# A change to a kernel

A Trainium2 kernel in Tile. Each change is traced through the code before it is run; then its result is given, and at the end why.

## The inputs

From the reference program:

~~~python
kernel_name = 'mk_gnn_resnorm_d1_gnn_r16_4ca5b6'
~~~

The reference program's inputs, by name, type and shape:

~~~text
x: float32 [3125, 768]
src: int32 [53125]
dst: int32 [53125]
edge_type_3: int32 [53125]
L0_gnn_W1: float32 [3, 768, 768]
L0_gnn_q1: float32 [768, 4]
L0_gnn_k1: float32 [768, 4]
L0_gnn_b1: float32 [768]
L0_gnn_W2: float32 [3, 768, 768]
L0_gnn_q2: float32 [768, 1]
L0_gnn_k2: float32 [768, 1]
L0_gnn_b2: float32 [768]
~~~

## The kernel

This version passes the check below. Parts that the changes do not touch are left out, as marked.

~~~python
from contextlib import ExitStack
import concourse.bass as bass
import concourse.tile as tile
from concourse import mybir
from concourse._compat import with_exitstack
from concourse.masks import make_identity
F32 = mybir.dt.float32
F32R = mybir.dt.float32r
F16 = mybir.dt.float16
BF = mybir.dt.bfloat16
I32 = mybir.dt.int32
AF = mybir.ActivationFunctionType
# ... lines 13 to 17 left out
P = 128
# ... lines 19 to 26 left out
SL = 17
# ... lines 28 to 42 left out
):
# ... lines 44 to 47 left out
    NB = (N + P - 1) // P
# ... lines 49 to 52 left out
    H1 = l1["H"]
# ... lines 54 to 62 left out
    V, S, G, T = nc.vector, nc.scalar, nc.gpsimd, nc.tensor
    OOB = float(1 << 20)
    dram = ctx.enter_context(tc.tile_pool(name="fdram", bufs=1, space=DRAM))
    keep = ctx.enter_context(tc.tile_pool(name="keep", bufs=1))
# ... lines 67 to 77 left out
    row = keep.tile([P, P], F32, name="frow")
    G.iota(row, pattern=[[1, P]], base=0, channel_multiplier=0, allow_small_or_imprecise_dtypes=True)
# ... lines 80 to 97 left out
    dl = keep.tile([P, NB, SL + 1], F32, name="fdl")
    rel = keep.tile([P, NB, SL], F32, name="rel")
    pall = keep.tile([P, NB, SL, H1], F32, name="pall")
# ... lines 101 to 110 left out
    class Buffers:
# ... lines 112 to 116 left out
        def __getitem__(self, key):
            t = share[self.at[key]]
            return t if key[0] == "row" else t[:, :D]
# ... lines 120 to 137 left out
    def prepare(work, bank, wide, half):
# ... lines 139 to 157 left out
        V.tensor_scalar(dB, di, BIG, None, op0=ALU.mult)
# ... lines 159 to 165 left out
        V.scalar_tensor_tensor(rx, si, float(R), ti, op0=ALU.mult, op1=ALU.add)
# ... lines 167 to 189 left out
        V.tensor_tensor(junk, dB, win[:, P:ET + P], op=ALU.is_equal)
# ... lines 191 to 211 left out
    def split_parts(work, pts, w, name="t"):
        parts = []
        for i, pt in enumerate(pts):
            H, L = (work.tile([P, 2, w if name != "t" else 2 * P], F32R, name=f"{name}{s}{i}",
                              bufs=2 if name == "t" else 1) for s in "HL")
            S.copy(H[:, :, :w], pt[:, :, :w])
# ... lines 218 to 228 left out
    def weights_kq(buf, work, psum, bank, wk, kqs, wH, wL, nodes, more):
# ... lines 230 to 239 left out
        def turn(m):
            raw = [buf["W", 2 * m + c] for c in range(2)]
            pts = transposes(psum, raw)
            for c in range(2):
                i = 2 * m + c
                S.copy(wH[:, i, :D], raw[c])
# ... lines 246 to 248 left out
        def product(m, parts):
# ... lines 250 to 253 left out
            S.copy(sm[:16], pk[:16, :2 * P])
# ... lines 255 to 277 left out
    def nodes_kq(buf, pre, work, psum, bank, wk, kqs, wH, wL, qq, more, edges_ready):
# ... lines 279 to 289 left out
        def product(m, parts):
# ... lines 291 to 294 left out
            S.copy(sm[:48, :w], pk[:48])
            return sm
        def place(m, sm):
# ... lines 298 to 304 left out
            S.copy(g[:, :nb], pb[:, :48 * nb].rearrange("p (c k) -> p c k", c=nb))
# ... lines 306 to 314 left out
        def first(i):
            g, i = divmod(i, 3)
            r, c = divmod(g, 2)
            if i == 0 and c == 0:
                buf.want("row", r)
# ... lines 320 to 328 left out
            o = buf["row", r]
            if c == 0:
                G.memset(o.rearrange("p (h f) -> p h f", h=H1)[:, :, F1:CW], 1.0)
            S.copy(o.rearrange("p (h f) -> p h f", h=H1)[:, 2 * c:2 * c + 2, :F1],
                   po.pop(g)[:, :HALF].rearrange("p (h f) -> p h f", h=2))
            if c == 1:
                nc.scalar.dma_start(tab1[:P * R, :].rearrange("(p r) f -> p r f", r=R)[:, r, :], o)
                buf.free("row", r)
# ... lines 337 to 367 left out
    def slot(k):
        return divmod(k - SLF + SL, SL) if k >= SLF else (0, k)
# ... lines 370 to 387 left out
    def at(t, rw, off, ap, s):
        c = t[rw:rw + 1, bass.ds(s + (FRONT + off), 1)]
# ... lines 390 to 419 left out
    def phase1(pre, work, psum, wH, wL, qq):
# ... lines 421 to 439 left out
        def a_index2(b):
            pT = st[b]["pi"]
            c = SL + 1
            V.tensor_scalar(dl[:, b, :], pT[:, c:2 * c], 1.0 / BIG, n_all[:, b:b + 1], op0=ALU.mult,
                            op1=ALU.subtract)
            inv = work.tile([P, SL], F32, name="inv", bufs=2)
            V.tensor_scalar(inv, dl[:, b, :SL], float(P), OOB, op0=ALU.is_ge, op1=ALU.mult)
# ... lines 447 to 453 left out
        def a_next(b):
            s = st[b]
            pT = s["pi"]
            T.matmul(pT[:, 64:65], ident[0:1, 0:1].to_broadcast([1, P]), dl[0:1, b, slots(b):slots(b) + 1],
# ... lines 458 to 464 left out
            V.tensor_scalar(junk, dl[:, b, :SL], own, 0.0, op0=ALU.is_lt, op1=ALU.add, accum_out=s["cnt"])
# ... lines 466 to 487 left out
        def a_q(b):
            s = st[b]
            V.tensor_scalar(s["sT"], s["sT"], cols[:, b:b + 1], None, op0=ALU.is_equal)
            s["oh"] = work.tile([P, SL, R * 3], F32, name="oh", bufs=2)
            V.tensor_tensor(s["oh"], rel[:, b, :, None].to_broadcast([P, SL, R * 3]),
                            rel3.rearrange("p r s -> p (r s)")[:, None, :].to_broadcast([P, SL, R * 3]),
                            op=ALU.is_equal)
# ... lines 495 to 503 left out
        def a_q3(b):
# ... lines 505 to 509 left out
            for c in range(2):
                n = min(hs, SL - c * hs)
                V.tensor_tensor(tq[:, c * hs:c * hs + n],
                                pq[:, c, :n * nq].rearrange("p (j h k) -> p j h k", j=n, h=H1),
                                s["oh"][:, c * hs:c * hs + n, None, :].to_broadcast([P, n, H1, R * 3]), op=ALU.mult)
            s["qe"] = work.tile([P, SL, H1], F32, name="qe", bufs=2)
            V.tensor_reduce(s["qe"], tq, AX.X, ALU.add)
        def a_alpha(b):
# ... lines 518 to 521 left out
            V.scalar_tensor_tensor(s["al"][:, 1:SL + 1, :], a, NEG_SLOPE, a, op0=ALU.mult, op1=ALU.max)
# ... lines 523 to 529 left out
        def a_scan(b):
# ... lines 531 to 538 left out
            S.activation(s["e"], s["e"], AF.Exp)
# ... lines 540 to 542 left out
        def a_put(b):
            V.tensor_copy(pall[:, b].rearrange("p j h -> p (j h)"), st.pop(b)["pa"][:, 3 * P:3 * P + H1 * SL])
# ... lines 545 to 556 left out
        def d_split(b):
            xr, p3 = st.pop(("x", b))
            xT = xt[b].rearrange("p s (c t) n -> p s c (t n)", c=2)
            S.copy(xT[:, 0], p3)
# ... lines 561 to 580 left out
        def d_row(b, r, c):
# ... lines 582 to 586 left out
            S.copy(to, po[:, :HALF].rearrange("p (h f) -> p h f", h=2))
# ... lines 588 to 601 left out
        def w_split(i):
            w = w2.pop(i)
            hl = work.tile([P, 2, D], F32R, name="w2hl", bufs=1)
            S.copy(hl[:, 0, :], w)
            V.tensor_sub(hl[:, 1, :], w, hl[:, 0, :].bitcast(F32))
            for s in range(2):
                j = work.tile([P, D], BF, name="w2j", bufs=1)
                V.scalar_tensor_tensor(j, w, 1.0, kq2[:, s, :], op0=ALU.mult, op1=ALU.mult,
                                       accum_out=wkq2[:, i, s:s + 1])
            nc.sync.dma_start(w2_d[i * P:(i + 1) * P, :].rearrange("p (s f) -> p s f", s=2), hl.bitcast(F32))
        a_index(0)
        a_index2(0)
        for j in range(SLF):
            a_gather(0, j)
        a_next(0)
        a_next2(0)
        a_load(pre, 1)
        q1s = work.tile([P, NB, H1 * R, 3], BF, name="q1s", bufs=1)
        split3([q1s[:, :, :, i] for i in range(3)], qq.rearrange("p b h r -> p b (h r)"), work, [P, NB, H1 * R])
        nc.sync.dma_start(q1_d[:NP, :].rearrange("(b p) k -> p b k", p=P), q1s.rearrange("p b k s -> p b (k s)"))
        nc.sync.dma_start(q1_d[NP:, :], als[0].rearrange("p j h -> p (j h)")[:, :H1 * R * 3 // 2].bitcast(BF))
        d_turn(1)
        d_split(1)
        x_load(pre, 2)
        for b in range(2):
            a_load2(work, b)
        def a_gathers(b):
            for j in range(slots(b)):
                a_gather(b, j)
        def a_loads(b):
            a_load(pre, b)
        def a_loads2(b):
            a_load2(work, b)
        def x_next(b):
            x_load(pre, b)
        GB = NB - 4
        groups = [(b, r, c) for b in range(1, GB) for r in range(R) for c in range(2)]
        groups += [(b, r, c) for r in range(R) for b in range(GB, NB) for c in range(2)]
        ev = {}
        chain = ((-6, a_index), (-6, a_index2), (-5, a_gathers), (-5, a_next), (-4, a_next2))
        for b in range(1, NB):
            for d, f in chain:
                ev.setdefault(6 * b + d + (b == 1), []).append((f, b))
        steps = ((-10, a_loads), (-9, a_loads2), (1, a_q), (2, a_q2),
                 (2, a_window), (3, a_q3), (4, a_alpha), (5, a_max), (6, a_scan), (7, a_back), (8, a_put))
        for b in reversed(range(NB)):
            for d, f in steps:
                d += 2 * (d >= 4 and b < 8) + (b == 2 and d == -10)
                if 6 * b + d >= 0:
                    ev.setdefault(6 * b + d, []).append((f, b))
        ev[6 * NB - 10].append((lambda b: a_last(), 0))
        for b in range(2, GB + 1):
            for d, f, o in ((-8, d_turn, 0), (-7, d_split, 0), (-7, x_next, 1)):
                ev.setdefault(6 * b + d, []).append((f, b + o))
        for n in range(max(ev) + 1):
            for f, b in ev.get(n, ()):
                f(b)
            b, i = divmod(n, 6)
            if n == 2:
                nc.sync.dma_start(share[3][:, :D], x[:P, :])
            if n == 8:
                V.tensor_add(share[4][:, :D], share[3][:, :D], b2r)
                nc.sync.dma_start(xb_d[:P, :], share[4][:, :D])
            m = n - 6 * (GB - 1)
            if m in (1, 3, 5):
                d_turn(GB + 1 + m // 2)
                d_split(GB + 1 + m // 2)
                if m < 5:
                    x_load(pre, GB + 2 + m // 2)
            if m in (9, 17):
                w2s = second_weights(m // 16, wH, wL)
            if 9 <= m < 25:
                next(w2s, None)
            if 2 <= b < 2 + R * DT:
                if i == 0:
                    w_load(b - 2)
                if i == 2:
                    w_split(b - 2)
            if n < len(groups):
                d_group(n, *groups[n])
# ... lines 682 to 687 stand in the diff
        gs = share
        NG = len(gs)
        rows = [work.tile([P, RW], F32, name=f"r2_{i}", bufs=1) for i in range(3)]
        for t in rows:
            V.memset(t[:, D + 2:D + 3], 1.0)
            V.memset(t[:, D + 3:], 0.0)
        st = {}
        blk = {}
        order = range(NB)
        ends2 = ends
        def gather(k):
# ... lines 699 to 713 stand in the diff
            for h in range(H1):
                c = slice(h * CW, (h + 1) * CW)
                S.activation(H[:, c], g[:, c], AF.Copy, scale=pall[:, b, j, h:h + 1])
            sel = work.tile([P, P], F32R, name="sel", bufs=4)
            (V if k % 3 == 0 else G).tensor_scalar(sel, row, dl[:, b, j:j + 1], None, op0=ALU.is_equal)
            st[k] = [sel, H]
        def low(k):
            if whole(k):
                return
            b, j = slot(k)
            g = gs[k % NG]
            H = st[k][1]
            L = work.tile([P, RW], F32R, name="L", bufs=3)
            for h in range(H1):
                c = slice(h * CW, (h + 1) * CW)
                V.scalar_tensor_tensor(L[:, c], g[:, c], pall[:, b, j, h:h + 1], H[:, c].bitcast(F32),
                                       op0=ALU.mult, op1=ALU.subtract)
            st[k].append(L)
        def sums(k):
            b, j = slot(k)
            if j == 0:
                blk[b] = {"acc": psum.tile([P, 2, 512], F32, name="acc", bufs=2)}
            acc = blk[b]["acc"]
            if whole(k):
                sel = st.pop(k)
                for h in range(H1):
                    c = slice(h % 2 * CW, (h % 2 + 1) * CW)
                    T.matmul(acc[:, h // 2, c], sel[:, h], gs[k % NG][:, h * CW:(h + 1) * CW], start=False,
                             stop=(k in ends2), skip_group_check=True)
                return
            sel, H, L = st.pop(k)
            for i, a in enumerate((H, L)):
                for c in range(2):
                    T.matmul(acc[:, c, :HW], sel, a[:, c * HW:(c + 1) * HW], start=(j == 0 and i == 0),
                             stop=(k in ends2 and i == 1), skip_group_check=True)
        def e_y(b):
            s = blk[b]
            acc = s["acc"][:, :, :HW].rearrange("p c (h f) -> p c h f", h=2)
            rz = work.tile([P, 2, 2], F32, name="rz", bufs=2)
            V.tensor_scalar(rz, acc[:, :, :, F1], EPS, None, op0=ALU.add)
            V.reciprocal(rz, rz)
            y = s["y"] = work.tile([P, D], F32, name="y", bufs=1)
            for h in range(H1):
                f = slice(h * F1, (h + 1) * F1)
                V.scalar_tensor_tensor(y[:, f], acc[:, h // 2, h % 2, :F1], rz[:, h // 2, h % 2:h % 2 + 1],
                                       bias1[:, f], op0=ALU.mult, op1=ALU.add)
        def e_x(b):
            s = blk[b]
            s["ey"] = work.tile([P, D], F32, name="ey", bufs=1)
            S.activation(s["ey"], s["y"], AF.Exp)
        def e_h(b):
            s = blk[b]
            V.tensor_scalar(s["ey"], s["ey"], 1.0, -1.0, op0=ALU.min, op1=ALU.add)
            V.scalar_tensor_tensor(s["ey"], s["y"], 0.0, s["ey"], op0=ALU.max, op1=ALU.add)
        def e_t(b):
            s = blk[b]
            pt = psum.tile([P, 2, 512], F32, name="pt", bufs=1)
            s["hT"] = work.tile([P, 2, DT, P], F32R, name="hT", bufs=2)
            for t in range(DT):
                T.transpose(pt[:, t // 3, (t % 3) * P:(t % 3 + 1) * P], s["ey"][:, t * P:(t + 1) * P], ident)
            s["pt"] = pt
        def e_s(b):
            s = blk[b]
            p3 = s["pt"][:, :, :3 * P]
            hT = s["hT"].rearrange("p s (c t) n -> p s c (t n)", c=2)
            S.copy(hT[:, 0], p3)
        def e_s2(b):
            s = blk[b]
            p3 = s["pt"][:, :, :3 * P]
            hT = s["hT"].rearrange("p s (c t) n -> p s c (t n)", c=2)
            V.tensor_sub(hT[:, 1], p3, hT[:, 0].bitcast(F32))
        def d_part(b, r, c, i):
            s = blk[b]
            if i == 0:
                s["po", r, c] = psum.tile([P, 512], F32, name="po", bufs=2)
            po, hT = s["po", r, c], s["hT"]
            wd = HW if c == 0 else HALF
            sl = slice(c * HW, c * HW + wd)
            for t in (2 * i, 2 * i + 1):
                for n, (k, w) in enumerate(((0, wH), (0, wL), (1, wH))):
                    T.matmul(po[:, :wd], hT[:, k, t, :], w[:, r * DT + t, sl], start=(t == 0 and n == 0),
                             stop=(t == DT - 1 and n == 2))
        def d_row(b, r, c):
# ... lines 797 to 800 left out
            S.copy(o[:, c * HW:c * HW + wd], po[:, :wd])
# ... lines 802 to 850 left out
    def phase3(work, psum):
# ... lines 852 to 865 left out
        def gather(k):
            b, j = slot(k)
# ... lines 868 to 883 left out
        def a_spread2(b, i):
            s = blk[b]
            bc, n = s["bc", i]
            S.copy(s["sT"][:, 4 * i * P:4 * i * P + n], bc[:, :n])
        def a_q(b):
            s = blk[b]
            V.tensor_scalar(s["sT"], s["sT"], cols[:, b:b + 1], None, op0=ALU.is_equal)
            s["oh"] = work.tile([P, SL, R * 3], F32, name="oh", bufs=2)
            V.tensor_tensor(s["oh"], rel[:, b, :, None].to_broadcast([P, SL, R * 3]),
                            rel3.rearrange("p r s -> p (r s)")[:, None, :].to_broadcast([P, SL, R * 3]),
                            op=ALU.is_equal)
# ... lines 895 to 907 left out
        def a_alpha(b):
# ... lines 909 to 919 left out
            V.scalar_tensor_tensor(al[:, 1:SL + 1], a, NEG_SLOPE, a, op0=ALU.mult, op1=ALU.max)
# ... lines 921 to 934 left out
        def a_exp(b):
            e = blk[b]["e"]
            S.activation(e, e, AF.Exp)
# ... lines 938 to 940 left out
        def a_put(b):
# ... lines 942 to 945 left out
            V.tensor_scalar(s["np"], s["pa"][:, 3 * P:3 * P + SL], -1.0, None, op0=ALU.mult)
        def whole(k):
            return k % 3 == 0 if late(k) else k * WHOLE[0] % WHOLE[1] < WHOLE[0]
        def late(k):
            return k >= NK - SL
        def high(k):
            b, j = slot(k)
            g = gs[:, k % NG, :]
            p = blk[b]["p"][:, j:j + 1]
            if whole(k):
                sel = work.tile([P, P], F32, name="selp", bufs=4)
                S.activation(sel, row, AF.Abs, bias=dl[:, b, j:j + 1], scale=-1.0)
                S.activation(sel, sel, AF.Relu, bias=p, scale=blk[b]["np"][:, j:j + 1])
                st[k] = [sel, g]
                return
            H = work.tile([P, RW], F32R, name="H", bufs=4)
            S.activation(H, g, AF.Copy, scale=p)
            sel = work.tile([P, P], F32R, name="sel", bufs=4)
            (G if late(k) else V).tensor_scalar(sel, row, dl[:, b, j:j + 1], None, op0=ALU.is_equal)
            st[k] = [sel, H]
        def low(k):
            if whole(k):
                return
            b, j = slot(k)
            g = gs[:, k % NG, :]
            L = work.tile([P, RW], F32R, name="L", bufs=3)
            V.scalar_tensor_tensor(L, g, blk[b]["p"][:, j:j + 1], st[k][1].bitcast(F32), op0=ALU.mult, op1=ALU.subtract)
            st[k].append(L)
        def sums(k):
            b, j = slot(k)
            sel, *parts = st.pop(k)
# ... lines 977 to 979 left out
            for i, a in enumerate(parts):
                for c in range(2):
                    T.matmul(acc[:, c, :HW], sel, a[:, c * HW:(c + 1) * HW], start=(j == 0 and i == 0),
                             stop=(k in ends and i == len(parts) - 1))
        def e_y(b):
# ... lines 985 to 991 left out
            V.scalar_tensor_tensor(yc, acc[:, :, :HALF], rz, yc, op0=ALU.mult, op1=ALU.add)
# ... lines 993 to 1002 left out
        def e_sd(b):
            sd = blk[b]["sd"]
            S.activation(sd, sd, AF.Sqrt)
        def e_low(b):
# ... lines 1007 to 1010 left out
            V.scalar_tensor_tensor(s["low"], s["mv"][:, 0:1], -1.0, sd, op0=ALU.mult, op1=ALU.mult)
        def e_out(b):
            s = blk[b]
            y = s["y"]
            S.activation(y, y, AF.Identity, bias=s["low"], scale=s["sd"])
# ... lines 1016 to 1055 left out
    with tc.manual_schedule():
        with tc.tile_pool(name="share", bufs=1) as pool:
            share = [pool.tile([P, RW], F32, name=f"share{i}") for i in range(9)]
            two = pall.rearrange("p b j h -> p (b j h)")
# ... lines 1060 to 1101 left out
):
# ... lines 1103 to 1106 left out
    NB = (N + P - 1) // P
# ... lines 1108 to 1113 left out
    NS = (E + NB * P) // P + 1
# ... lines 1115 to 1118 left out
    const = ctx.enter_context(tc.tile_pool(name="const", bufs=1))
# ... lines 1120 to 1124 left out
    row = const.tile([P, P], F32, name="row")
    nc.gpsimd.iota(row, pattern=[[1, P]], base=0, channel_multiplier=0,
# ... lines 1127 to 1131 left out
    dl = const.tile([P, NS], F32, name="dl")
# ... lines 1133 to 1164 left out
    def table_rows(ly, work):
        H = ly["H"]
        F = D // H
        rows = [work.tile([P, D + 2 * H], F32, name=f"row{i}", bufs=1) for i in range(3)]
# ... lines 1169 to 1171 left out
    def dense(ly, block, w, rows, tab, qtab, work, psum, before=None):
# ... lines 1173 to 1213 left out
    def count_edges(prep):
# ... lines 1215 to 1228 left out
        nc.vector.scalar_tensor_tensor(erec[:, :, 0], eti, float(NP), srci, op0=ALU.mult, op1=ALU.add)
        nc.vector.scalar_tensor_tensor(erec[:, :, 1], eti, float(NP), dsti, op0=ALU.mult, op1=ALU.add)
        nc.vector.scalar_tensor_tensor(erec[:, :, 2], blk, -float(P), dsti, op0=ALU.mult, op1=ALU.add)
        oh = prep.tile([EP, NB, ET], BF, name="oh")
        nc.vector.tensor_tensor(oh, blk[:, None, :].to_broadcast([EP, NB, ET]),
                                row[:EP, :NB, None].to_broadcast([EP, NB, ET]), op=ALU.is_equal)
# ... lines 1235 to 1245 left out
        nc.vector.tensor_scalar(below, row[:EP, :EP], col[:EP], None, op0=ALU.is_gt)
# ... lines 1247 to 1249 left out
    def place_edges(prep, psum, erec, oh, s, cnt, below, ones):
# ... lines 1251 to 1263 left out
        nc.vector.tensor_scalar(base, start[:EP, :NB], float(P), -1.0, op0=ALU.mult, op1=ALU.add)
# ... lines 1265 to 1275 left out
        to = prep.tile([EP, ET], I32, name="to")
        nc.vector.scalar_tensor_tensor(to, lo, float(NS), hi, op0=ALU.mult, op1=ALU.add)
        scattered = []
        for t in range(ET):
            i = nc.gpsimd.indirect_dma_start(out=rec_d, out_offset=_index(to[:, t:t + 1]),
                                             in_=erec[:, t, :], in_offset=None)
            tc.declare_no_dep(i.ins, group="records", reason="no two edges share a row")
# ... lines 1283 to 1294 left out
        for b in range(NB):
            at, end = start[:, b:b + 1], start[:, b + 1:b + 2]
            nc.vector.scalar_tensor_tensor(sb, ks, at, sb, op0=ALU.is_ge, op1=ALU.add)
            nc.vector.scalar_tensor_tensor(first, ks, at, first, op0=ALU.is_equal, op1=ALU.add)
            nc.vector.scalar_tensor_tensor(last, ks1, end, last, op0=ALU.is_equal, op1=ALU.add)
        nc.vector.tensor_scalar(first, first, -4.0 * BIG, None, op0=ALU.mult)
        nc.vector.tensor_scalar(last, last, -float(NOWHERE), float(NOWHERE), op0=ALU.mult, op1=ALU.add)
        nc.vector.scalar_tensor_tensor(last, sb, float(P), last, op0=ALU.mult, op1=ALU.add)
        nc.vector.tensor_scalar(dest, last, col, None, op0=ALU.add)
        return scattered
    def read_slots(prep, psum, scattered):
        i = nc.gpsimd.dma_start(rec, rec_d.rearrange("(p k) c -> p k c", k=NS))
        whole = mybir.DependencyInfo(mybir.DependencyClass.Sync, mybir.DependencyReason.DATA)
        for j in scattered:
            tc.add_manual_dep(i.ins, j.name, whole, reason="every record is in place")
        nc.vector.tensor_copy(dl, rec[:, :, 2])
        for k0 in range(0, NSP, P):
# ... lines 1312 to 1314 left out
            nc.tensor.transpose(pd[:m, :], dl[:, k0:k0 + m], ident)
# ... lines 1316 to 1320 left out
    def edges(ly, tab, qtab, agg, work, psum):
# ... lines 1322 to 1340 left out
        def scores(k):
# ... lines 1342 to 1344 left out
            nc.vector.scalar_tensor_tensor(al, al, NEG_SLOPE, al, op0=ALU.mult, op1=ALU.max)
            sT = work.tile([P, P], F32, name="sT", bufs=6)
            nc.vector.tensor_scalar(sT, s["drow"], col, None, op0=ALU.is_equal)
            pen = work.tile([P, P], BF, name="pen", bufs=4)
            nc.vector.tensor_scalar(pen, s["drow"], col, -BIG, op0=ALU.not_equal, op1=ALU.mult)
            sel = work.tile([P, P], F32, name="sel", bufs=7)
            nc.vector.tensor_scalar(sel, row, dl[:, k:k + 1], None, op0=ALU.is_equal)
            s.update(al=al, sT=sT, pen=pen, sel=sel)
# ... lines 1353 to 1379 left out
        def weights(k):
# ... lines 1381 to 1386 left out
            for h in range(H):
                nc.scalar.activation(sw[:, h, :], s["sel"], AF.Copy, scale=p[:, h:h + 1])
# ... lines 1389 to 1405 left out
        def gather_up(k):
# ... lines 1407 to 1409 left out
            if H == 1:
                nc.vector.scalar_tensor_tensor(
                    acc.rearrange("p (c f) -> p c f", c=2), old.rearrange("p (c f) -> p c f", c=2), s["sc"],
                    s["po"][:, :, :AW // 2], op0=ALU.mult, op1=ALU.add)
            else:
                c = F + 1
                for h in range(H):
                    nc.vector.scalar_tensor_tensor(
                        acc[:, h * c:(h + 1) * c], old[:, h * c:(h + 1) * c], s["sc"][:, h:h + 1],
                        s["po"][:, h // 2, (h % 2) * c:(h % 2 + 1) * c], op0=ALU.mult, op1=ALU.add)
# ... lines 1420 to 1434 left out
    def per_node(ly, n, a, plus, work):
# ... lines 1436 to 1442 left out
        for h in range(H):
            f = slice(h * F, (h + 1) * F)
            nc.vector.scalar_tensor_tensor(y[:n, f], a3[:n, h, :F], rz[:n, h:h + 1], plus[:n, f],
                                           op0=ALU.mult, op1=ALU.add)
        return y
    def spread_bias(ly, work):
        b = work.tile([P, D], F32, name="bias", bufs=1)
# ... lines 1450 to 1501 left out
    with tc.tile_pool(name="fwork", bufs=3) as work:
        bias2 = spread_bias(l2, work)
        for b in range(NB):
# ... lines 1505 to 1521 left out
            nc.vector.scalar_tensor_tensor(low[:n], mv[:n, 0:1], -1.0, sd[:n], op0=ALU.mult, op1=ALU.mult)
            o = work.tile([P, D], F32, name="o")
            nc.scalar.activation(o[:n], y[:n], AF.Identity, bias=low[:n], scale=sd[:n])
# ... lines 1525 to 1554 left out
~~~

## The check

Each version is built for the chip and then run in the instruction-level simulator with its race detector on. The run must end, and the outputs must be finite and agree with the reference within bounds. A version can fail by a data race, a semaphore race, a deadlock, NaN or inf, wrong values, a read of memory that it has not written, or a refusal by the build. The simulator fills memory that was never written with NaN and refuses most reads of bytes that still belong to an earlier tile. Tile gives a tile its slot at its first write; tiles of one tag take their slots in the order in which the code first writes them, while other ready work may be reordered; a deadlock over slots is found when the kernel is built.

## Change 1, to the kernel above

~~~diff
--- before.py
+++ after.py
@@ -682,6 +682,8 @@
             if 0 < n <= len(groups):
                 d_row(*groups[n - 1])
     def phase2(work, psum, wH, wL):
+        minus = work.tile([P, 2, SL, H1], F32, name="minus", bufs=1)
+        V.tensor_scalar(minus, pall[:, 0:2], -1.0, None, op0=ALU.mult)
         bias1 = work.tile([P, D], F32, name="fbias1", bufs=1)
         nc.sync.dma_start(bias1, l1["b"][None, :].to_broadcast([P, D]))
         last_w2 = second_weights(R - 1, wH, wL)
@@ -699,15 +701,21 @@
             b, j = slot(k)
             gather_rows(gs[k % NG], tab1, b, j)
         def whole(k):
-            return k < 8 and k % 2 == 1
+            return k % 3 if k < 20 and slot(k)[1] else 0
         def high(k):
             b, j = slot(k)
             g = gs[k % NG]
             if whole(k):
                 sel = work.tile([P, H1, P], F32, name="L", bufs=3)
+                if whole(k) == 2:
+                    t = work.tile([P, P], F32, name="off", bufs=2)
+                    S.activation(t, row, AF.Abs, bias=dl[:, b, j:j + 1], scale=-1.0)
                 for h in range(H1):
-                    V.tensor_scalar(sel[:, h], row, dl[:, b, j:j + 1], pall[:, b, j, h:h + 1],
-                                    op0=ALU.is_equal, op1=ALU.mult)
+                    if whole(k) == 2:
+                        S.activation(sel[:, h], t, AF.Relu, bias=pall[:, b, j, h:h + 1], scale=minus[:, b, j, h:h + 1])
+                    else:
+                        V.tensor_scalar(sel[:, h], row, dl[:, b, j:j + 1], pall[:, b, j, h:h + 1],
+                                        op0=ALU.is_equal, op1=ALU.mult)
                 st[k] = sel
                 return
             H = work.tile([P, RW], F32R, name="H", bufs=4)
~~~

### Trace

1. The hunks in order.
 - Head of `phase2`: a new work tile `minus` `[P, 2, SL, H1]` F32, bufs=1, and one Vector op that writes `-pall[:, 0:2]`.
 - `whole(k)`: was true for k = 1, 3, 5, 7. It now returns 0, 1 or 2, with nonzero values for k < 20, k % 3 != 0 and slot index j != 0.
 - `high(k)`: when `whole(k) == 2`, a new tile `t` (tag "off", bufs=2, `[P, P]` F32) is written by ScalarE, and four ScalarE Relu ops write `sel[:, h]` in tag "L". When it is 1, the old Vector op stays.
 - No PSUM tile, DMA or explicit semaphore changes.

2. Source of `minus`. It reads `pall[:, 0:2]`. Phase 1 writes each block with `V.tensor_copy(pall[:, b].rearrange("p j h -> p (j h)"), ...[:, 3 * P:3 * P + H1 * SL])`, which covers every j and h. Is `a_put` scheduled for b = 0 and b = 1? The step is (8, a_put) with `d += 2` for d >= 4 and b < 8, so the events are 10 and 16. Both are at least 0, and the loop runs to `max(ev)`. Both blocks are fully written before `phase2` begins its code. Writer and reader are on Vector, and Tile tracks the pair and supplies the wait. That matters because the Trainium skill's VectorE page says that the DRAIN does not make a same-engine read-after-write safe. The shapes match: `[P, 2, 17, H1]` on both sides. SBUF to SBUF with an immediate scalar is legal.

3. Index range of `minus`. For k < SLF, `slot` gives (0, k); otherwise it gives divmod(k - SLF + 17, 17). The highest k with value 2 is 17 (17 % 3 = 2). Block 2 starts at k = SLF + 17, so b = 2 at k = 17 would need SLF <= 0. Even k = 19 would need SLF <= 2, and that one takes the Vector branch, which does not read `minus`. So b is 0 or 1 for every read of `minus`. It closes without the hidden value of SLF.

4. Value of the ScalarE form. An ACTIVATE computes func(scale * in + bias). The first op gives t = |dl - row|. The second gives Relu(p - p * t). At t = 0 the result is p. At t = 1 it is exactly 0. At t >= 2 it is negative before Relu, hence 0. This needs integer `dl` and p >= 0. The passing Vector form compares `row` with `dl` by `is_equal`, so members of the block have exact integers; `dl` comes from `1.0 / BIG` scaling minus a count. Could a foreign slot give a fraction within 1 of a row number? Phase 3 applies the same Abs and Relu pair to the same `dl` and `row`, with `s["np"]` as the negated weight, so the fractions are excluded by its use on whole slots. For the sign, `S.activation(s["e"], s["e"], AF.Exp)` feeds `pall`, and the exponentials are nonnegative. A large |dl|, for an unused slot, times a finite p remains finite and negative. The values agree with the Vector form.

5. Operands of the new ops. `bias=dl[:, b, j:j + 1]`, `bias=pall[..., h:h + 1]` and `scale=minus[..., h:h + 1]` are `[P, 1]` SBUF pointers, which ScalarE accepts. Input and output are F32 in SBUF. Abs and Relu are in every table set according to the ScalarE page ("relu, copy, identity, abs"), so no wrong table arises beside Exp.

6. Matmul accumulation. A whole slot uses `start=False` on all four products. Is a bank always opened by a `start=True`? `slot(k)[1]` forces 0 at j = 0, so k = 0 and k = SLF take the split path, where `start=(j == 0 and i == 0)` opens both `acc[:, c, :HW]`. The following whole slots write columns `h % 2 * CW` up to at most 2·CW of the same banks, and the split path writes `H1 * CW` columns as two HW halves, so those columns were opened. Without the j test, a block-1 first slot could have been whole. The test closes this.

7. The stop flag. A last slot of block 0 may now be whole. Then `stop=(k in ends2)` is set on h = 0 and h = 1, both into one bank. The PSUM page says that `last_mm` has no observable effect, and `skip_group_check=True` is on every one of these matmuls. The h = 1 columns differ from those of h = 0 anyway. `e_y` reads after all of them.

8. The other users of `whole`. `low` returns on a truthy value and `sums` takes `sel = st.pop(k)`; `high` stores a bare `sel` for values 1 and 2. `sel, H, L` is unpacked only when the value is 0. In `high` the local `t` is assigned under `whole(k) == 2` and read under the same test, so the outer loop's `t` over `rows` is not touched.

9. Slots of tag "L", bufs=3. Whole slots take one in `high`, others take one in `low`. Suppose `low` lags `high` by one trip. With `high` ahead of `low` in a trip, the order is high1, low0, high2, high4, low3, high5, high7, low6. high4 waits for sums(0), which has its low0 already. low3 waits for sums(1). high5 waits for sums(2). high7 waits for sums(3), after low3. There is no cycle. With a lag of two it is high1, high2, low0, high4, high5, low3, high7: high4 waits for sums(0), with low0 ahead of it. A lag of three gives the same order. Only a lag of four puts high1, high2, high4 ahead of low0, and that would be a cycle. The calling loop is left out. Tags "H" and "sel" have bufs=4 and live from `high` to `sums`, which fits only a short lag. Possible, unlikely.

10. Tag "off", bufs=2. Each `t` is written and read four times by ScalarE within one `high`. The third use waits only on earlier ScalarE reads. No cycle.

11. Gather buffers. A whole slot keeps `gs[k % NG]` until `sums(k)`, with NG = 9. `gather(k + 9)` must come after that in code. The old k = 1, 3, 5, 7 needed the same of gathers 10 to 16. The calls for k = 8 to 19 are in the unseen loop; nothing printed makes the distance depend on k.

12. Space. `minus` is 2·17·4·4 = 544 bytes and "off" is 1,024 bytes per partition. "L" stays sized by `[P, RW]`, since 4·128·4 = 2,048 bytes is less than 4·RW with RW > 768. The growth is about 1.5 KiB; the total cannot be formed.

13. Weighing. No printed line gives a fault. What remains is the unseen loop's lag (step 9), the gather distance (step 11) and the space total (step 12). The riskiest new access is `minus[:, b, j, h:h + 1]` with only two blocks, closed by `k < 20` together with `slot`; next is `start=False` on more slots, closed by `slot(k)[1]`. The forecast is a pass.

Verdict before the run: it passes the check (chance of passing: 79 in 100).

### Result

The version passed the check. It also gave the right result on a Trainium2 chip.

## Why change 1 passed

A near version read memory that it had not written, or went out of bounds:

~~~text
RuntimeError: Attempt to read data for psum tensor acc_8795 (id: 320) accessed memory that's potentially conflicting with
  - px_7627 (line 552, id: 288)
~~~

From that version to this one:

~~~diff
--- before.py
+++ after.py
@@ -702,5 +702,5 @@
             gather_rows(gs[k % NG], tab1, b, j)
         def whole(k):
-            return k % 3 if k < 20 else 0
+            return k % 3 if k < 20 and slot(k)[1] else 0
         def high(k):
             b, j = slot(k)
~~~

The weak point is the opening of each block's `acc`. A split slot sets `start=(j == 0 and i == 0)`, while a whole slot always passes `start=False`. The first slot of every block must therefore be split. `whole` now tests `slot(k)[1]`, so j = 0 returns 0, and the split path's first two matmuls (i = 0, c = 0 and 1) open one bank each.

The near version differs only in that test. Block 0 was safe there, because 0 % 3 is 0. Block 1 begins at k = SLF. SLF is not printed, but if it is under 20 and not a multiple of 3, that slot becomes whole. No later slot of block 1 has j = 0, so nothing in block 1 would open `acc`. The message fits: a read for psum tensor `acc_8795` met `px_7627`, an earlier tile in that PSUM. That the tile is block 1's `acc` is likely; the message names no block.

The rule is on the PSUM page: a matmul without `first_mm` accumulates where the written bit is set, so it would add onto px's leftovers. The message shows the simulator refusing such a read. The near version on a chip is not run.

The old `whole`, true for k = 1, 3, 5, 7, was safe for block 1 as long as SLF was not one of those. The Abs and Relu form gives p at distance 0 and 0 from distance 1 on, given integer `dl` and p >= 0.

The trace in hindsight. Step 6 decided it: it found that `slot(k)[1]` forces the split path at j = 0 and named what happens without it. Step 13 ranked this second, behind `minus`; the near run shows it was the place that breaks.

A false step: step 9, "Only a lag of four"; by its own ordering any lag of four or more puts high1, high2 and high4 ahead of low0.

Step 9's lag, step 11's gather distance and step 12's total rested on left-out lines. The build and run settle them for this version: no slot deadlock, no overwritten gather buffer that was caught, and enough space. Step 4's integer `dl` leaned on phase 3's use of the same form; the correct result supports it.

To carry over. When a change lets more slots take a matmul path that always passes `start=False`, check the first slot of every accumulation block, not just k = 0: one matmul there must still open each bank, unless VectorE memsets the region to 0.0 first and no matmul on it passes `start=True`.
